# A change to a kernel

A Trainium2 kernel in raw Bass. Each change is traced through the code before it is run; then its result is given, and at the end why.

## The inputs

From the reference program:

~~~python
kernel_name = 'mk_early_fusion_d1_tok_img1024_r4_94aa29'
~~~

The reference program's inputs, by name, type and shape:

~~~text
x: float32 [8, 3, 128, 128]
txt: float32 [8, 77, 256]
L0_tok_Wp: float32 [256, 768]
L0_tok_b: float32 [256]
L0_attn_q_w1: float32 [256, 256]
L0_attn_q_b1: float32 [256]
L0_attn_q_w2: float32 [256, 256]
L0_attn_q_b2: float32 [256]
L0_attn_k_w1: float32 [256, 256]
L0_attn_k_b1: float32 [256]
L0_attn_k_w2: float32 [256, 256]
L0_attn_k_b2: float32 [256]
L0_attn_v_w: float32 [256, 256]
L0_attn_v_b: float32 [256]
L0_attn_g_w: float32 [256, 256]
L0_attn_g_b: float32 [256]
L0_attn_p_w: float32 [256, 256]
L0_attn_p_b: float32 [256]
L0_ffn_Wg: float32 [256, 8]
L0_ffn_W1: float32 [8, 256, 352]
L0_ffn_W2: float32 [8, 256, 352]
L0_ffn_W3: float32 [8, 352, 256]
L0_ffn_Ws1: float32 [256, 704]
L0_ffn_Ws2: float32 [256, 704]
L0_ffn_Ws3: float32 [704, 256]
~~~

## The kernel

This version passes the check below. Parts that the changes do not touch are left out, as marked.

~~~python
from contextlib import ExitStack
import concourse.bass as bass
from concourse import mybir
F32 = mybir.dt.float32
U32 = mybir.dt.uint32
ALU = mybir.AluOpType
ACT = mybir.ActivationFunctionType
AX_X = mybir.AxisListType.X
P = 128
B, CH, IMG = 8, 3, 128
PATCH = 16
NP = (IMG // PATCH) ** 2
NT = 77
N = NP + NT
T = B * N
C = 256
KC = C // P
PD = CH * PATCH * PATCH
# ... lines 19 to 22 left out
E = 8
H = 352
HS = 704
KH = -(-H // P)
KS = -(-HS // P)
NCH = 3
CW = T // NCH
TI = B // 2
TA = TI + B
XS = 8
TF = -(-T // P)
LAST = T - (TF - 1) * P
SLOTS = (2 * T + E * (P - 1)) // P
# ... lines 36 to 38 left out
def rows_of(i):
    return P if i < TF - 1 else LAST
def fused_layer(nc, x, txt, Wp, tok_b, q_w1, q_b1, q_w2, q_b2, k_w1, k_b1, k_w2, k_b2, v_w, v_b,
# ... lines 42 to 46 left out
    with ExitStack() as ctx:
        at = [-(-nc.sbuf_base // 32) * 32]
        def place(name, shape, dt=F32, where=None):
            size = 4
            for n in shape[1:]:
                size *= n
            size = -(-size // 32) * 32
            off = at[0] if where is None else where[0]
            t = nc.alloc_sbuf_tensor_at(name, shape, dt, offset=off)
            if where is None:
                at[0] += size
            else:
                where[0] += size
                assert where[0] <= where[1], (name, where)
            return t
        def sem(name):
            return ctx.enter_context(nc.semaphore(name))
# ... lines 64 to 67 left out
        xst = place("xst", [P, CH, PATCH * IMG // 2], where=under)
        xrs = place("xrs", [P, CH, PATCH * IMG // 2], where=under)
        wpn = place("wpn", [P, KC, PD], where=under)
# ... lines 71 to 74 left out
        wT = place("wT", [P, 7, KC, C])
        xs = place("xs", [P, XS, C], where=[w0, w0 + 4 * KC * C * 4])
        QW1, KW1, VW, GW, QW2, KW2, PW = range(7)
        a0 = at[0]
        xT = place("xT", [P, KC, T])
        q1T = place("q1T", [P, KC, T])
# ... lines 81 to 87 stand in the diff
        lg = place("lg", [P, TF, E], where=over)
        lg2 = place("lg2", [P, TF, E], where=over)
        eq = place("eq", [P, TF, E], where=over)
# ... lines 91 to 97 left out
        dif = place("dif", [P, TF], where=over)
        ex = place("ex", [P, TF], where=over)
        exs = place("exs", [P, TF], where=over)
        cnt = place("cnt", [P, E], where=over)
        cmpt = place("cmpt", [P, E, TF], where=over)
        ntl = place("ntl", [P, E], where=over)
# ... lines 104 to 123 stand in the diff
        over = [g0, at[0]]
        hsT = place("hsT", [P, KS, T], where=over)
        sl_x = place("sl_x", [P, 2, C], where=over)
# ... lines 127 to 130 left out
        sl_y = place("sl_y", [P, 2, C], where=over)
        n0 = at[0]
# ... lines 133 to 143 stand in the diff
        before = place("before", [P, P])
        blocks = place("blocks", [P, KC, P])
# ... lines 146 to 148 left out
        gb = place("gb", [P, C])
        qkb = place("qkb", [P, 2 * C])
        pb = place("pb", [P, C])
        cb = place("cb", [P, 3, KC])
        wg = place("wg", [P, KC, E])
        eps = place("eps", [P, 1])
        empty = place("empty", [P, ROW])
        st = place("st", [P, TA, 6])
        mv = place("mv", [P, TA, 2])
        rs = place("rs", [P, TA])
        rs2 = place("rs2", [P, TA])
# ... lines 160 to 165 left out
        tail = place("tail", [P, SLOTS, ROW - C])
        dg = place("dg", [P, SLOTS])
# ... lines 168 to 173 stand in the diff
        ld_b, ld_ws, ld_we = sem("ld_b"), sem("ld_ws"), sem("ld_we")
        ld_xs = [sem(f"ld_xs{i}") for i in range(TF)]
        ld_hb = sem("ld_hb")
        ld_tail = sem("ld_tail")
        h_out, slot_zero = sem("h_out"), sem("slot_zero")
        mix_out = [sem(f"mix_out{b}") for b in range(B)]
        slot_out, out_init = sem("slot_out"), sem("out_init")
        sl_ld = [sem(f"sl_ld{i}") for i in range(2)]
        sl_add = sem("sl_add")
        k_set, k_ready, k_empty, w3_z = sem("k_set"), sem("k_ready"), sem("k_empty"), sem("w3_z")
        wp_t, wp_c, x_t, x_c = sem("wp_t"), sem("wp_c"), sem("x_t"), sem("x_c")
        xr_a, xr_d = sem("xr_a"), sem("xr_d")
        posb_r, emb, hi_r = sem("posb_r"), sem("emb"), sem("hi_r")
        w_t, w_c = sem("w_t"), sem("w_c")
# ... lines 188 to 195 stand in the diff
        rt, rt_both, rt_pre, rt_dif, rt_ex, rt_done, rt_row = (
            sem(n) for n in ("rt", "rt_both", "rt_pre", "rt_dif", "rt_ex", "rt_done", "rt_row"))
        s_up, s_sil, s_h, s_dn, s_o = (sem(n) for n in ("s_up", "s_sil", "s_h", "s_dn", "s_o"))
        sl_tx, sl_xc, sl_a, sl_b, sl_si, sl_hr, sl_th, sl_hc, sl_yp, sl_yr, sl_d, sl_g = (
            sem(n) for n in ("sl_tx", "sl_xc", "sl_a", "sl_b", "sl_si", "sl_hr", "sl_th", "sl_hc",
                             "sl_yp", "sl_yr", "sl_d", "sl_g"))
        block = ctx.enter_context(nc.Block())
        def cols(u):
            if u < TI:
                return P, slice(u * P, (u + 1) * P)
            return NT, slice(B * NP + (u - TI) * NT, B * NP + (u - TI + 1) * NT)
        def tile_of(gp, j):
            return gp if j == 0 else TI + 2 * gp + j - 1
        def last_batch(i):
            return (i * P + rows_of(i) - 1) // N
        def by_row(t, c):
            return t[:, c, :].rearrange("p (r w k) -> p w r k", w=8, k=PATCH)
# ... lines 213 to 220 stand in the diff
            for b in range((i * P) // N, last_batch(i) + 1):
                q.wait_ge(mix_out[b], 32)
# ... lines 223 to 235 stand in the diff
            sp_.dma_start(wg[:, :, :], Wg.rearrange("(k p) e -> p k e", p=P)).then_inc(ld_wn, 16)
            hv = h_dram.rearrange("(b t) c -> b t c", t=N)
            sp_.dma_start(hv[:, NP:N, :].rearrange("b t c -> b (t c)"), txt.rearrange("b t c -> b (t c)")).then_inc(h_out, 16)
            for i in range(TI):
                sp_.wait_ge(hi_r, i + 1)
                for j in range(2):
# ... lines 242 to 249 stand in the diff
            sp_.wait_ge(xn_t, 6)
            sp_.dma_start(hb[:, 0:TF - 1, :], h_dram[0:(TF - 1) * P, :].rearrange("(i p) c -> p i c", p=P)).then_inc(ld_hb, 16)
            sp_.dma_start(hb[0:LAST, TF - 1, :], h_dram[(TF - 1) * P:T, :]).then_inc(ld_hb, 16)
            sp_.wait_ge(emb, TI)
            sp_.wait_ge(w_t, 7)
            full = H // P
            for e in range(E):
                sp_.dma_start(w12[:, e, :, 0:H], W1[e].rearrange("(k p) h -> p k h", p=P)).then_inc(ld_we, 16)
                sp_.dma_start(w12[:, e, :, H:2 * H], W2[e].rearrange("(k p) h -> p k h", p=P)).then_inc(ld_we, 16)
                sp_.dma_start(w3[:, e, 0:full, :], W3[e, 0:full * P, :].rearrange("(k p) c -> p k c", p=P)).then_inc(ld_we, 16)
                sp_.dma_start(w3[KH * P - H:P, e, full, :], W3[e, full * P:H, :]).then_inc(ld_we, 16)
            mix_rows = mix_dram.rearrange("b (t c) -> (b t) c", c=C)
            loaded = 0
            for b in range(B):
                v = mix_dram[b].rearrange("(h d n) -> d h n", h=HEADS, n=HD)
                r = (b % 2) * NP
                sp_.wait_ge(at_g, 2 * b + 2)
                sp_.dma_start(v[0:NP], ogi[r:r + NP, b % 2, :].rearrange("p (h n) -> p h n", n=HD)).then_inc(mix_out[b], 16)
# ... lines 268 to 273 stand in the diff
            while loaded < TF:
                load_rows(sp_, loaded, mix_rows)
                loaded += 1
            for i in range(TF):
                sp_.wait_ge(s_o, i + 1)
                sp_.dma_start(out2d[i * P:i * P + rows_of(i), :], h2[0:rows_of(i), i, :]).then_inc(out_init, 16)
                if i == 4:
                    sp_.wait_ge(slot_out, 2 * TF * 16)
# ... lines 282 to 294 left out
        def _(pool):
# ... lines 296 to 347 left out
            for s in range(SLOTS):
# ... lines 349 to 351 left out
                pool.indirect_dma_start(
                    out=out2d, out_offset=bass.IndirectOffsetOnAxis(ap=idx[:, s:s + 1], axis=0),
                    in_=sl_y[:, s % 2, :], in_offset=None, bounds_check=T - 1, oob_is_err=False,
                    compute_op=ALU.add).then_inc(sl_add, 16)
            pool.wait_ge(sl_add, SLOTS * 16)
# ... lines 357 to 362 stand in the diff
            for n, w in enumerate((q_b1, k_b1, v_b)):
                act.dma_start(cb[:, n, :], w.rearrange("(k p) -> p k", p=P), allow_slow_non_contiguous=True).then_inc(ld_b, 16)
            act.dma_start(gb[:, :], row(g_b)).then_inc(ld_b, 16)
# ... lines 366 to 376 stand in the diff
            for f in range(7):
                act.wait_ge(w_t, f + 1)
# ... lines 379 to 447 stand in the diff
                               ACT.Copy).then_inc(sl_xc, 1)
            def silu(s, j):
                act.wait_ge(sl_a, s + 1)
                act.activation(sl_s[:, j, :], ps[:, 4 * j, 0:H], ACT.Silu).then_inc(sl_si, 1)
# ... lines 452 to 480 left out
        def _(dve):
# ... lines 482 to 506 left out
            for i in range(TI):
                dve.wait_ge(emb, i + 1)
                dve.tensor_tensor(hI[:, i, :], ps[:, i, 0:C], posb[:, :], ALU.add).then_inc(hi_r, 1)
                dve.wait_ge(hi_r, i + 1)
                dve.bn_stats(st[:, i, :], hI[:, i, :]).then_inc(st_r, 1)
                dve.wait_ge(st_r, 2 + B + i)
                dve.bn_aggr(mv[:, i, :], st[:, i, :]).then_inc(mv_r, 1)
            dve.wait_ge(sd_r, 2)
            dve.reciprocal(rs2[:, 0:TI], rs[:, 0:TI]).then_inc(rs_r, 1)
            dve.wait_ge(rs_r, 2)
# ... lines 517 to 537 stand in the diff
                if b >= 2:
                    dve.wait_ge(at_z, b - 1)
# ... lines 540 to 553 stand in the diff
                if b == 0:
# ... lines 555 to 610 stand in the diff
                steps[0] += 1
                ins.then_inc(rt, 1)
# ... lines 613 to 625 left out
            then(dve.scalar_tensor_tensor(out=lg2[:, :, :].rearrange("p t e -> p (t e)"),
                                          in0=oh1[:, :, :].rearrange("p t e -> p (t e)"), scalar=-BIG,
                                          in1=lg[:, :, :].rearrange("p t e -> p (t e)"), op0=ALU.mult, op1=ALU.add))
# ... lines 629 to 641 stand in the diff
            then(dve.reciprocal(xn2[:, :, C + 1], exs[:, :]))
            then(dve.tensor_tensor(xn2[:, :, C + 2], ex[:, :], xn2[:, :, C + 1], ALU.mult))
# ... lines 644 to 650 stand in the diff
            then(dve.tensor_reduce(ntl[:, :], cmpt[:, :, :], AX_X, ALU.add))
            then(dve.tensor_tensor(cume[:, :, :], e_lt[:, :, :], ntl[:, :].unsqueeze(1).broadcast_to([P, E, E]), ALU.mult))
            then(dve.tensor_reduce(base[:, :], cume[:, :, :], AX_X, ALU.add))
# ... lines 654 to 659 left out
            then(dve.tensor_copy(posu[:, :, :], posf[:, :, :]))
            then(dve.tensor_tensor(cmps[:, :, :], upto[:, :].unsqueeze(1).broadcast_to([P, SLOTS, E]),
                                   slot_no[:, :].unsqueeze(2).broadcast_to([P, SLOTS, E]), ALU.is_le))
# ... lines 663 to 669 stand in the diff
                dve.wait_ge(s_dn, i + 1)
                dve.tensor_tensor(h2[0:n, i, :], ps[0:n, DOWN[i % 4], 0:C], h2[0:n, i, :], ALU.add).then_inc(s_o, 1)
            dve.wait_ge(ld_tail, 16)
            dve.tensor_copy(idx[:, :], tail[:, :, 0]).then_inc(sl_g, 1)
            dve.tensor_tensor(dg[:, :], tail[:, :, 1], tail[:, :, 2], ALU.subtract).then_inc(sl_d, 1)
# ... lines 675 to 699 left out
        def _(pe):
# ... lines 701 to 726 left out
            for f in range(7):
                if f >= 4:
                    pe.wait_ge(w_c, f - 3)
                for k in range(KC):
                    for m in range(KC):
                        ins = pe.transpose(ps[:, 4 + f % 4, k * C + m * P:k * C + (m + 1) * P],
# ... lines 733 to 739 stand in the diff
                    pe.wait_ge(xn_c, f - 3)
                for k in range(KC):
                    for j in range(2):
# ... lines 743 to 774 stand in the diff
                                        start=(k == 0), stop=(k == KC - 1))
                ins.then_inc(sp, 1)
            def gram(b):
# ... lines 778 to 784 stand in the diff
                    ins = pe.matmul(ps[:, b % 2, qc], qk[0:NT, s, 1 + b % 2, kc], qk[0:NT, s, 1 + b % 2, qc],
                                    start=False, stop=True)
# ... lines 787 to 795 stand in the diff
                if b >= 2:
# ... lines 797 to 896 stand in the diff
                    pe.wait_ge(s_o, i - 3)
                for k in range(KS):
                    r = P if k < KS - 1 else HS - k * P
# ... lines 900 to 982 left out
~~~

## The check

Each version is built for the chip and then run in the instruction-level simulator with its race detector on. The run must end, and the outputs must be finite and agree with the reference within bounds. A version can fail by a data race, a semaphore race, a deadlock, NaN or inf, wrong values, a read of memory that it has not written, or a refusal by the build. The simulator fills memory that was never written with NaN and refuses most reads of bytes that still belong to an earlier tile.

## Change 1, to the kernel above

~~~diff
--- before.py
+++ after.py
@@ -81,7 +81,7 @@
         k1T = place("k1T", [P, KC, T])
         vT = place("vT", [P, KC, T])
         over = [a0, at[0]]
-        h2 = place("h2", [P, TF, C], where=over)
+        ws12 = place("ws12", [P, KC, 2 * HS], where=over)
         xn2 = place("xn2", [P, TF, ROW], where=over)
         x2T = place("x2T", [P, KC, T], where=over)
         sil = place("sil", [P, 2, CW], where=over)
@@ -104,20 +104,16 @@
         cume = place("cume", [P, E, E], where=over)
         base = place("base", [P, E], where=over)
         upto = place("upto", [P, E], where=over)
-        cmps = place("cmps", [P, SLOTS, E], where=over)
         esl = place("esl", [P, SLOTS], where=over)
         esu = place("esu", [P, SLOTS], U32, where=over)
-        adr = place("adr", [P, TF, E], where=over)
-        prd = place("prd", [P, 2, TF, E], where=over)
-        posf = place("posf", [P, 2, TF], where=over)
-        posu = place("posu", [P, 2, TF], U32, where=over)
         g0 = at[0]
         g = place("g", [P, TA, C])
         qk = place("qk", [P, 2, 3, 2 * C])
-        spy = place("spy", [P, 2, 2 * C])
-        spa = place("spa", [P, 2, 2 * C])
+        spy = place("spy", [P, 3, 2 * C])
+        spa = place("spa", [P, 3, 2 * C])
         mm2 = place("mm2", [P, 2, C])
-        mz = place("mz", [P, 2, C])
+        zs = place("zs", [P, 2, KC])
+        zr = place("zr", [P, 2, KC])
         mm3 = place("mm3", [P, 2, C])
         ogi = place("ogi", [P, 2, C])
         ogt = place("ogt", [P, 2, C])
@@ -133,11 +129,10 @@
         xn = place("xn", [P, TA, C])
         hI = place("hI", [P, TI, C])
         tx = place("tx", [P, B, C])
-        at[0] += 2048
         over = [n0, at[0]]
-        ws12 = place("ws12", [P, KC, 2 * HS], where=over)
         ws3 = place("ws3", [P, KS, C], where=over)
         hb = place("hb", [P, TF, C], where=over)
+        h2 = place("h2", [P, TF, C], where=over)
         xsT = place("xsT", [P, 2, C])
         ident = place("ident", [P, P])
         ones = place("ones", [P, P])
@@ -168,6 +163,11 @@
         own = place("own", [P, SLOTS])
         gate = place("gate", [P, SLOTS])
         idx = place("idx", [P, SLOTS], U32)
+        cmps = place("cmps", [P, SLOTS, E])
+        adr = place("adr", [P, TF, E])
+        prd = place("prd", [P, 2, TF, E])
+        posf = place("posf", [P, 2, TF])
+        posu = place("posu", [P, 2, TF], U32)
         assert at[0] <= nc.sbuf_usable_end, at[0]
         ps = ctx.enter_context(nc.psum_tensor("ps", [P, 8, 512], F32))
         ld_wp, ld_x, ld_tx, ld_wn = sem("ld_wp"), sem("ld_x"), sem("ld_tx"), sem("ld_wn")
@@ -188,8 +188,8 @@
         st_r, mv_r, sd_r, rs_r, xn_r, xn_t, xn_c = (sem(n) for n in ("st_r", "mv_r", "sd_r", "rs_r", "xn_r", "xn_t", "xn_c"))
         p1, p1_c, pg, pg_b, pg_c = (sem(n) for n in ("p1", "p1_c", "pg", "pg_b", "pg_c"))
         sp, sp_y, sp_a, sp_e, sp_l, sp_q = (sem(n) for n in ("sp", "sp_y", "sp_a", "sp_e", "sp_l", "sp_q"))
-        at_a, at_m, at_m2, at_z, at_zb, at_r, at_m3, at_o, at_g = (
-            sem(n) for n in ("at_a", "at_m", "at_m2", "at_z", "at_zb", "at_r", "at_m3", "at_o", "at_g"))
+        at_a, at_m, at_m2, at_z, at_zs, at_r, at_zb, at_m3, at_o, at_g = (
+            sem(n) for n in ("at_a", "at_m", "at_m2", "at_z", "at_zs", "at_r", "at_zb", "at_m3", "at_o", "at_g"))
         hb_r, xs_t, xs_c, y_p, h2_r, st2, mv2, sd2, rs2_r, n2, n2_t, n2_c, r_l, lg_r, lg_z = (
             sem(n) for n in ("hb_r", "xs_t", "xs_c", "y_p", "h2_r", "st2", "mv2", "sd2", "rs2_r", "n2",
                              "n2_t", "n2_c", "r_l", "lg_r", "lg_z"))
@@ -213,8 +213,12 @@
         def by_patch(t, c):
             return t[:, c, :].rearrange("p (w r k) -> p w r k", w=8, k=PATCH)
         CONSTS = 12
+        P1 = [(c, w, m) for c in range(NCH - 1, -1, -1) for w in range(3) for m in range(KC)]
         BIASES = 10
-        PAIR = (0, 2, 4)
+        PAIR = (2, 6)
+        UPS = [(m, c) for c in range(NCH) for m in range(KS)]
+        GROUPS = [(2 * k, 2 * k + 1) for k in range(TF // 2)] + [(TF - 1,)]
+        EARLY = 2 * (TI - 1)
         DOWN = (0, 1, 2, 3)
         def load_rows(q, i, mix_rows):
             n = rows_of(i)
@@ -223,13 +227,13 @@
             if i >= XS:
                 q.wait_ge(xs_t, i - XS + 1)
             q.dma_start(xs[0:n, i % XS, :], mix_rows[i * P:i * P + n, :]).then_inc(ld_xs[i], 16)
+        def load_x(q, hf):
+            for b in range(B):
+                q.dma_start(xst[hf * 64 + 8 * b:hf * 64 + 8 * b + 8, :, :],
+                            x[b].rearrange("c (n h r) w -> h n c (r w)", h=2, r=PATCH // 2)[hf]).then_inc(ld_x, 16)
         @block.sync
         def _(sp_):
-            sp_.dma_start(wpn[:, :, :], Wp.rearrange("(k p) d -> p k d", p=P)).then_inc(ld_wp, 16)
-            for hf in range(2):
-                for b in range(B):
-                    sp_.dma_start(xst[hf * 64 + 8 * b:hf * 64 + 8 * b + 8, :, :],
-                                  x[b].rearrange("c (n h r) w -> h n c (r w)", h=2, r=PATCH // 2)[hf]).then_inc(ld_x, 16)
+            load_x(sp_, 0)
             sp_.dma_start(tx[0:NT, :, :], txt.rearrange("b t c -> t b c")).then_inc(ld_tx, 16)
             for n, w in enumerate((q_w1, k_w1, v_w, g_w, q_w2, k_w2, p_w)):
                 sp_.dma_start(wnat[:, n, :, :], w.rearrange("(k p) c -> p k c", p=P)).then_inc(ld_wn, 16)
@@ -242,8 +246,6 @@
                     sp_.dma_start(hv[2 * i + j, 0:NP, :], hI[j * NP:(j + 1) * NP, i, :]).then_inc(h_out, 16)
             sp_.wait_ge(xn_t, 6)
             sp_.wait_ge(h_out, 16 * (1 + B))
-            for n, w in enumerate((Ws1, Ws2)):
-                sp_.dma_start(ws12[:, :, n * HS:(n + 1) * HS], w.rearrange("(k p) h -> p k h", p=P)).then_inc(ld_ws, 16)
             full = HS // P
             sp_.dma_start(ws3[:, 0:full, :], Ws3[0:full * P, :].rearrange("(k p) c -> p k c", p=P)).then_inc(ld_ws, 16)
             sp_.dma_start(ws3[0:HS - full * P, full, :], Ws3[full * P:HS, :]).then_inc(ld_ws, 16)
@@ -268,6 +270,10 @@
                 sp_.dma_start(v[NP:N], ogt[0:NT, b % 2, :].rearrange("p (h n) -> p h n", n=HD)).then_inc(mix_out[b], 16)
                 if b == 0:
                     continue
+                if b == B - 2:
+                    sp_.wait_ge(sp, 3 * TI)
+                    for n, w in enumerate((Ws1, Ws2)):
+                        sp_.dma_start(ws12[:, :, n * HS:(n + 1) * HS], w.rearrange("(k p) h -> p k h", p=P)).then_inc(ld_ws, 16)
                 while last_batch(loaded) < b:
                     load_rows(sp_, loaded, mix_rows)
                     loaded += 1
@@ -357,6 +363,8 @@
         @block.scalar
         def _(act):
             row = lambda a: a.partition_broadcast(P)
+            act.dma_start(wpn[:, :, :], Wp.rearrange("(k p) d -> p k d", p=P)).then_inc(ld_wp, 16)
+            load_x(act, 1)
             for j in range(2):
                 act.dma_start(posb[j * NP:(j + 1) * NP, :], pos).then_inc(ld_b, 16)
             act.dma_start(tokb[:, :], row(tok_b)).then_inc(ld_b, 16)
@@ -366,11 +374,11 @@
             act.dma_start(qkb[:, 0:C], row(q_b2)).then_inc(ld_b, 16)
             act.dma_start(qkb[:, C:2 * C], row(k_b2)).then_inc(ld_b, 16)
             act.dma_start(pb[:, :], row(p_b)).then_inc(ld_b, 16)
-            act.wait_ge(ld_x, 32 * B)
-            act.activation(by_patch(xrs, 1), by_row(xst, 1), ACT.Copy).then_inc(xr_a, 1)
             for f in range(3):
                 act.wait_ge(wp_t, f + 1)
                 act.activation(wpT[:, 2 * f:2 * f + 2, :], ps[:, f, :].rearrange("p (a c) -> p a c", a=2), ACT.Copy).then_inc(wp_c, 1)
+            act.wait_ge(ld_x, 32 * B)
+            act.activation(by_patch(xrs, 1), by_row(xst, 1), ACT.Copy).then_inc(xr_a, 1)
             act.wait_ge(k_ready, CONSTS)
             act.wait_ge(mv_r, B)
             act.activation(rs[:, TI:TA], mv[:, TI:TA, 1], ACT.Sqrt, bias=eps[:, 0:1]).then_inc(sd_r, 1)
@@ -379,69 +387,81 @@
                 act.activation(wT[:, f, :, :], ps[:, 4 + f % 4, :].rearrange("p (a c) -> p a c", a=2), ACT.Copy).then_inc(w_c, 1)
             act.wait_ge(mv_r, TA)
             act.activation(rs[:, 0:TI], mv[:, 0:TI, 1], ACT.Sqrt, bias=eps[:, 0:1]).then_inc(sd_r, 1)
-            for f in range(6):
+            def xn_copy(f):
                 act.wait_ge(xn_t, f + 1)
                 w = 2 * NT if f < 4 else 2 * P
                 c0 = B * NP + f * w if f < 4 else (f - 4) * w
                 act.activation(xT[:, :, c0:c0 + w], ps[:, f % 4, :].rearrange("p (k c) -> p k c", k=KC)[:, :, 0:w], ACT.Copy).then_inc(xn_c, 1)
-            n = 0
-            for w, dst in enumerate((q1T, k1T, vT)):
-                for c in range(NCH):
-                    for m in range(KC):
-                        act.wait_ge(p1, n + 1)
-                        act.activation(dst[:, m, c * CW:(c + 1) * CW], ps[:, 4 + n % 4, 0:CW], ACT.Gelu,
-                                       bias=cb[:, w, m:m + 1]).then_inc(p1_c, 1)
-                        n += 1
+            for f in range(4):
+                xn_copy(f)
+            def soft(v):
+                r, _c = cols(tile_of(v // 3, v % 3))
+                act.wait_ge(sp_y, v + 1)
+                if v >= 3:
+                    act.wait_ge(sp_q, v - 2)
+                act.activation(spa[0:r, v % 3, :], spy[0:r, v % 3, :], ACT.Abs).then_inc(sp_a, 1)
+                act.wait_ge(sp_a, v + 1)
+                act.activation(spa[0:r, v % 3, :], spa[0:r, v % 3, :], ACT.Exp, scale=-1.0).then_inc(sp_e, 1)
+                act.wait_ge(sp_e, v + 1)
+                act.activation(spa[0:r, v % 3, :], spa[0:r, v % 3, :], ACT.Ln, bias=1.0).then_inc(sp_l, 1)
+            def mix_copy(k):
+                act.wait_ge(xs_t, k + 1)
+                if k >= 1:
+                    act.wait_ge(y_p, k)
+                n = len(GROUPS[k])
+                act.activation(xsT[:, 0:n, :], ps[:, 6, 0:n * C].rearrange("p (a c) -> p a c", c=C), ACT.Copy).then_inc(xs_c, 1)
+            for n, (c, w, m) in enumerate(P1):
+                if n == 0:
+                    act.wait_ge(ld_b, 16 * BIASES)
+                if n == len(P1) // NCH:
+                    xn_copy(4)
+                    xn_copy(5)
+                act.wait_ge(p1, n + 1)
+                act.activation((q1T, k1T, vT)[w][:, m, c * CW:(c + 1) * CW], ps[:, 4 + n % 4, 0:CW], ACT.Gelu,
+                               bias=cb[:, w, m:m + 1]).then_inc(p1_c, 1)
+            act.preload_act_table_set("natural_log_exp_and_others")
+            for v in range(3):
+                soft(v)
             for u in range(TA):
                 act.wait_ge(pg_b, u + 1)
                 r, _c = cols(u)
                 act.activation(g[0:r, u, :], g[0:r, u, :], ACT.Gelu).then_inc(pg_c, 1)
-            def soft(v):
-                r, _c = cols(tile_of(v // 3, v % 3))
-                act.wait_ge(sp_y, v + 1)
-                if v >= 2:
-                    act.wait_ge(sp_q, v - 1)
-                act.activation(spa[0:r, v % 2, :], spy[0:r, v % 2, :], ACT.Abs).then_inc(sp_a, 1)
-                act.wait_ge(sp_a, v + 1)
-                act.activation(spa[0:r, v % 2, :], spa[0:r, v % 2, :], ACT.Exp, scale=-1.0).then_inc(sp_e, 1)
-                act.wait_ge(sp_e, v + 1)
-                act.activation(spa[0:r, v % 2, :], spa[0:r, v % 2, :], ACT.Ln, bias=1.0).then_inc(sp_l, 1)
             act.preload_act_table_set("natural_log_exp_and_others")
-            for v in range(3):
-                soft(v)
             for gp in range(TI):
                 if gp + 1 < TI:
-                    soft(3 * gp + 3)
-                for b in (2 * gp, 2 * gp + 1):
-                    act.wait_ge(at_z, b + 1)
-                    act.activation(mz[:, b % 2, :], ps[:, 2 + b % 2, 0:C], ACT.Copy, bias=float(C - 1)).then_inc(at_zb, 1)
-                if gp + 1 < TI:
-                    soft(3 * gp + 4)
-                    soft(3 * gp + 5)
-            for k in range(TF + 3):
-                if k < TF:
-                    act.wait_ge(xs_t, k + 1)
-                    if k >= 2:
-                        act.wait_ge(y_p, k - 1)
-                    act.activation(xsT[:, k % 2, :], ps[:, k % 2, 0:C], ACT.Copy).then_inc(xs_c, 1)
-                i = k - 1
-                if 0 <= i < TF:
-                    act.wait_ge(mv2, i + 1)
-                    act.activation(rs[:, i:i + 1], mv[:, i, 1:2], ACT.Sqrt, bias=eps[:, 0:1]).then_inc(sd2, 1)
-                i = k - 3
-                if 0 <= i < TF:
-                    n = rows_of(i)
-                    act.wait_ge(n2_t, i + 1)
-                    act.activation(x2T[:, :, i * P:i * P + n], ps[:, 4 + i % 2, 0:C].rearrange("p (k c) -> p k c", k=KC)[:, :, 0:n],
-                                   ACT.Copy).then_inc(n2_c, 1)
-            act.wait_ge(rt_dif, 1)
-            act.activation(ex[:, :], dif[:, :], ACT.Exp).then_inc(rt_ex, 1)
-            for v in range(KS * NCH):
-                m = P if v // NCH < KS - 1 else HS - (KS - 1) * P
+                    for j in range(3):
+                        soft(3 * gp + 3 + j)
+                if gp >= 1:
+                    mix_copy(gp - 1)
+            def deviations(i0, i1):
+                act.wait_ge(mv2, i1)
+                act.activation(rs[:, i0:i1], mv[:, i0:i1, 1], ACT.Sqrt, bias=eps[:, 0:1]).then_inc(sd2, 1)
+            def x2_copy(i):
+                n = rows_of(i)
+                act.wait_ge(n2_t, i + 1)
+                act.activation(x2T[:, :, i * P:i * P + n], ps[:, i % 2, 0:C].rearrange("p (k c) -> p k c", k=KC)[:, :, 0:n],
+                               ACT.Copy).then_inc(n2_c, 1)
+            def silu_up(v):
+                m = P if UPS[v][0] < KS - 1 else HS - (KS - 1) * P
                 act.wait_ge(s_up, v + 1)
                 if v >= 2:
                     act.wait_ge(s_h, v - 1)
-                act.activation(sil[0:m, v % 2, :], ps[0:m, PAIR[v % 3], 0:CW], ACT.Silu).then_inc(s_sil, 1)
+                act.activation(sil[0:m, v % 2, :], ps[0:m, PAIR[v % 2], 0:CW], ACT.Silu).then_inc(s_sil, 1)
+            act.wait_ge(at_o, B)
+            deviations(0, EARLY)
+            for i in range(EARLY):
+                x2_copy(i)
+            mix_copy(TI - 1)
+            mix_copy(TI)
+            deviations(EARLY, TF)
+            for v in range(KS):
+                silu_up(v)
+            for i in range(EARLY, TF):
+                x2_copy(i)
+            act.wait_ge(rt_dif, 1)
+            act.activation(ex[:, :], dif[:, :], ACT.Exp).then_inc(rt_ex, 1)
+            for v in range(KS, len(UPS)):
+                silu_up(v)
             def x_copy(s, j):
                 act.wait_ge(sl_tx, s + 1)
                 act.activation(sl_xT[:, j, :].rearrange("p (k c) -> p k c", k=KC), ps[:, 4 * j:4 * j + 2, 384:512],
@@ -517,21 +537,19 @@
             for u in range(TI):
                 dve.tensor_scalar(xn[:, u, :], hI[:, u, :], mv[:, u, 0:1], rs2[:, u:u + 1],
                                   ALU.subtract, ALU.mult).then_inc(xn_r, 1)
-            for u in range(TA):
-                r, _c = cols(u)
-                dve.wait_ge(pg, u + 1)
-                dve.tensor_tensor(g[0:r, u, :], ps[0:r, u % 4, 0:C], gb[0:r, :], ALU.add).then_inc(pg_b, 1)
             def soft_in(v):
                 r, _c = cols(tile_of(v // 3, v % 3))
                 dve.wait_ge(sp, v + 1)
-                dve.tensor_tensor(spy[0:r, v % 2, :], ps[0:r, 4 + v % 2, :], qkb[0:r, :], ALU.add).then_inc(sp_y, 1)
+                if v >= 3:
+                    dve.wait_ge(sp_q, v - 2)
+                dve.tensor_tensor(spy[0:r, v % 3, :], ps[0:r, 4 + v % 2, :], qkb[0:r, :], ALU.add).then_inc(sp_y, 1)
             def soft_out(v):
                 r, _c = cols(tile_of(v // 3, v % 3))
                 dve.wait_ge(sp_l, v + 1)
                 if v >= 6:
                     dve.wait_ge(at_a, 2 * (v // 3 - 1))
-                dve.scalar_tensor_tensor(out=qk[0:r, (v // 3) % 2, v % 3, :], in0=spy[0:r, v % 2, :], scalar=0.0,
-                                         in1=spa[0:r, v % 2, :], op0=ALU.max, op1=ALU.add).then_inc(sp_q, 1)
+                dve.scalar_tensor_tensor(out=qk[0:r, (v // 3) % 2, v % 3, :], in0=spy[0:r, v % 3, :], scalar=0.0,
+                                         in1=spa[0:r, v % 3, :], op0=ALU.max, op1=ALU.add).then_inc(sp_q, 1)
             def masked(b):
                 j = b % 2
                 dve.wait_ge(at_a, b + 1)
@@ -540,14 +558,20 @@
                 dve.tensor_tensor(mm2[:, j, :], ps[:, j, 0:C], blocks[:, :, :].rearrange("p k c -> p (k c)"), ALU.mult).then_inc(at_m, 1)
                 dve.wait_ge(at_m, b + 1)
                 dve.tensor_tensor(mm2[:, j, :], mm2[:, j, :], ident2[:, :, :].rearrange("p k c -> p (k c)"), ALU.add).then_inc(at_m2, 1)
+            def inverses(gp):
+                for j in range(2):
+                    dve.wait_ge(at_z, 2 * gp + j + 1)
+                    dve.tensor_scalar(zs[:, j, :], ps[:, j, C:C + KC], float(C - 1), None, ALU.add).then_inc(at_zs, 1)
+                dve.wait_ge(at_zs, 2 * gp + 2)
+                if gp:
+                    dve.wait_ge(at_zb, 2 * gp)
+                dve.reciprocal(zr[:, :, :], zs[:, :, :]).then_inc(at_r, 1)
             def scaled(b):
                 j = b % 2
                 dve.wait_ge(at_zb, b + 1)
-                dve.reciprocal(mz[:, j, :], mz[:, j, :]).then_inc(at_r, 1)
-                dve.wait_ge(at_r, b + 1)
                 if b >= 2:
                     dve.wait_ge(at_o, b - 1)
-                dve.tensor_tensor(mm3[:, j, :], mm2[:, j, :], mz[:, j, :], ALU.mult).then_inc(at_m3, 1)
+                dve.tensor_tensor(mm3[:, j, :], ps[:, j, C:2 * C], mm2[:, j, :], ALU.mult).then_inc(at_m3, 1)
             def gate_mix(b):
                 j, r = b % 2, (b % 2) * NP
                 dve.wait_ge(at_o, b + 1)
@@ -555,56 +579,79 @@
                     dve.wait_ge(pg_c, TA)
                 if b >= 2:
                     dve.wait_ge(mix_out[b - 2], 32)
-                dve.tensor_tensor(ogi[r:r + NP, j, :], ps[r:r + NP, 6 + j, 0:C], g[r:r + NP, b // 2, :], ALU.mult).then_inc(at_g, 1)
-                dve.tensor_tensor(ogt[0:NT, j, :], ps[0:NT, 6 + j, C:2 * C], g[0:NT, TI + b, :], ALU.mult).then_inc(at_g, 1)
-            soft_in(0)
-            soft_in(1)
-            soft_out(0)
-            soft_in(2)
-            soft_out(1)
-            soft_out(2)
+                dve.tensor_tensor(ogi[r:r + NP, j, :], ps[r:r + NP, 2 + j, 0:C], g[r:r + NP, b // 2, :], ALU.mult).then_inc(at_g, 1)
+                dve.tensor_tensor(ogt[0:NT, j, :], ps[0:NT, 2 + j, C:2 * C], g[0:NT, TI + b, :], ALU.mult).then_inc(at_g, 1)
+            def stream(k):
+                dve.wait_ge(y_p, k + 1)
+                for a, i in enumerate(GROUPS[k]):
+                    n = rows_of(i)
+                    dve.wait_ge(hb_r, i + 1)
+                    dve.tensor_tensor(h2[0:n, i, :], ps[0:n, 7, a * C:(a + 1) * C], hb[0:n, i, :], ALU.add).then_inc(h2_r, 1)
+                for i in GROUPS[k]:
+                    n = rows_of(i)
+                    dve.wait_ge(h2_r, i + 1)
+                    dve.bn_stats(st[0:n, i, :], h2[0:n, i, :]).then_inc(st2, 1)
+                for i in GROUPS[k]:
+                    n = rows_of(i)
+                    dve.wait_ge(st2, i + 1)
+                    dve.bn_aggr(mv[0:n, i, :], st[0:n, i, :]).then_inc(mv2, 1)
+            def normed(k, i0, i1):
+                dve.wait_ge(sd2, k + 1)
+                dve.reciprocal(rs2[:, i0:i1], rs[:, i0:i1]).then_inc(rs2_r, 1)
+                dve.wait_ge(rs2_r, k + 1)
+                for i in range(i0, i1):
+                    n = rows_of(i)
+                    dve.tensor_scalar(xn2[0:n, i, 0:C], h2[0:n, i, :], mv[0:n, i, 0:1], rs2[0:n, i:i + 1],
+                                      ALU.subtract, ALU.mult).then_inc(n2, 1)
+            for v in range(3):
+                soft_in(v)
+            for u in range(TA):
+                r, _c = cols(u)
+                dve.wait_ge(pg, u + 1)
+                dve.tensor_tensor(g[0:r, u, :], ps[0:r, u % 4, 0:C], gb[0:r, :], ALU.add).then_inc(pg_b, 1)
+                if u % 2 and u // 2 < 3:
+                    soft_out(u // 2)
             for gp in range(TI):
                 more = gp + 1 < TI
+                v = 3 * gp + 3
                 masked(2 * gp)
                 masked(2 * gp + 1)
                 if more:
-                    soft_in(3 * gp + 3)
-                    soft_out(3 * gp + 3)
+                    soft_in(v)
+                inverses(gp)
+                if more:
+                    soft_in(v + 1)
+                    soft_out(v)
                 scaled(2 * gp)
                 scaled(2 * gp + 1)
                 if more:
-                    soft_in(3 * gp + 4)
-                    soft_in(3 * gp + 5)
+                    soft_in(v + 2)
+                    soft_out(v + 1)
                 gate_mix(2 * gp)
                 gate_mix(2 * gp + 1)
                 if more:
-                    soft_out(3 * gp + 4)
-                    soft_out(3 * gp + 5)
+                    soft_out(v + 2)
+                if gp >= 1:
+                    stream(gp - 1)
             dve.wait_ge(at_o, B)
             dve.memset(lg[:, :, :], 0.0).then_inc(lg_z, 1)
-            for i in range(TF + 3):
-                if i < TF:
-                    n = rows_of(i)
-                    dve.wait_ge(y_p, i + 1)
-                    dve.wait_ge(hb_r, i + 1)
-                    dve.tensor_tensor(h2[0:n, i, :], ps[0:n, 2 + i % 2, 0:C], hb[0:n, i, :], ALU.add).then_inc(h2_r, 1)
-                    dve.wait_ge(h2_r, i + 1)
-                    dve.bn_stats(st[0:n, i, :], h2[0:n, i, :]).then_inc(st2, 1)
-                    dve.wait_ge(st2, i + 1)
-                    dve.bn_aggr(mv[0:n, i, :], st[0:n, i, :]).then_inc(mv2, 1)
-                k = i - 1
-                if 0 <= k < TF:
-                    n = rows_of(k)
-                    dve.wait_ge(sd2, k + 1)
-                    dve.reciprocal(rs2[:, k:k + 1], rs[:, k:k + 1]).then_inc(rs2_r, 1)
-                    dve.wait_ge(rs2_r, k + 1)
-                    dve.tensor_scalar(xn2[0:n, k, 0:C], h2[0:n, k, :], mv[0:n, k, 0:1], rs2[0:n, k:k + 1],
-                                      ALU.subtract, ALU.mult).then_inc(n2, 1)
+            normed(0, 0, EARLY)
+            stream(TI - 1)
+            stream(TI)
+            normed(1, EARLY, TF)
+            def shared_h(v):
+                m, c = UPS[v]
+                r = P if m < KS - 1 else HS - m * P
+                dve.wait_ge(s_sil, v + 1)
+                dve.tensor_tensor(hsT[0:r, m, c * CW:(c + 1) * CW], sil[0:r, v % 2, :], ps[0:r, PAIR[v % 2] + 1, 0:CW],
+                                  ALU.mult).then_inc(s_h, 1)
+            for v in range(KS):
+                shared_h(v)
             dve.wait_ge(lg_z, 1)
             dve.wait_ge(r_l, TF)
             full = (TF - 1) * E
-            dve.tensor_copy(lg[:, 0:TF - 1, :], ps[:, 6, 0:full].rearrange("p (t e) -> p t e", e=E)).then_inc(lg_r, 1)
-            dve.tensor_copy(lg[0:LAST, TF - 1, :], ps[0:LAST, 6, full:full + E]).then_inc(lg_r, 1)
+            dve.tensor_copy(lg[:, 0:TF - 1, :], ps[:, 4, 0:full].rearrange("p (t e) -> p t e", e=E)).then_inc(lg_r, 1)
+            dve.tensor_copy(lg[0:LAST, TF - 1, :], ps[0:LAST, 4, full:full + E]).then_inc(lg_r, 1)
             dve.wait_ge(lg_r, 2)
             steps = [0]
             def then(ins, s=rt):
@@ -629,13 +676,7 @@
             best(lg2, m2, mx2, oh2)
             dve.tensor_tensor(both[:, :, :], oh1[:, :, :], oh2[:, :, :], ALU.add).then_inc(rt_both, 1)
             dve.tensor_tensor(dif[:, :], m2[:, :], m1[:, :], ALU.subtract).then_inc(rt_dif, 1)
-            def shared_h(v):
-                m, c = v // NCH, v % NCH
-                r = P if m < KS - 1 else HS - m * P
-                dve.wait_ge(s_sil, v + 1)
-                dve.tensor_tensor(hsT[0:r, m, c * CW:(c + 1) * CW], sil[0:r, v % 2, :], ps[0:r, PAIR[v % 3] + 1, 0:CW],
-                                  ALU.mult).then_inc(s_h, 1)
-            for v in range(4):
+            for v in range(KS, KS + 4):
                 shared_h(v)
             dve.wait_ge(rt_ex, 1)
             then(dve.tensor_scalar(exs[:, :], ex[:, :], 1.0, None, ALU.add))
@@ -644,7 +685,7 @@
             then(dve.tensor_scalar(xn2[:, :, C + 3], mx1[:, :], -1.0, float(E), ALU.mult, ALU.add))
             then(dve.tensor_copy(xn2[:, :, C], tok_no[:, :]))
             dve.wait_ge(rt_pre, 1)
-            pre = ps[:, 7, 0:(TF + 1) * E].rearrange("p (t e) -> p t e", e=E)
+            pre = ps[:, 5, 0:(TF + 1) * E].rearrange("p (t e) -> p t e", e=E)
             then(dve.tensor_copy(cnt[:, :], pre[:, TF, :]))
             then(dve.tensor_tensor(cmpt[:, :, :], cnt[:, :].unsqueeze(2).broadcast_to([P, E, TF]),
                                    tile_at[:, :].unsqueeze(1).broadcast_to([P, E, TF]), ALU.is_gt))
@@ -663,7 +704,7 @@
             then(dve.tensor_reduce(esl[:, :], cmps[:, :, :], AX_X, ALU.add))
             then(dve.tensor_scalar(esl[:, :], esl[:, :], float(E - 1), None, ALU.min))
             dve.tensor_copy(esu[:, :], esl[:, :]).then_inc(rt_done, 1)
-            for v in range(4, KS * NCH):
+            for v in range(KS + 4, len(UPS)):
                 shared_h(v)
             for i in range(TF):
                 n = rows_of(i)
@@ -733,7 +774,7 @@
                                            wnat[:, f, m, k * P:(k + 1) * P], ident[:, :])
                 ins.then_inc(w_t, 1)
             pe.wait_ge(hi_r, TI)
-            for f in range(6):
+            def xn_turn(f):
                 r, u0, s = (NT, TI + 2 * f, 2 * f + 2) if f < 4 else (P, 2 * (f - 4), B + 2 * (f - 4) + 2)
                 pe.wait_ge(xn_r, s)
                 if f >= 4:
@@ -743,32 +784,27 @@
                         ins = pe.transpose(ps[:, f % 4, k * C + j * r:k * C + (j + 1) * r],
                                            xn[0:r, u0 + j, k * P:(k + 1) * P], ident[0:r, 0:r])
                 ins.then_inc(xn_t, 1)
-            pe.wait_ge(xn_c, 6)
+            for f in range(4):
+                xn_turn(f)
             pe.wait_ge(w_c, 7)
-            n = 0
-            for w in (QW1, KW1, VW):
-                for c in range(NCH):
-                    for m in range(KC):
-                        if n >= 4:
-                            pe.wait_ge(p1_c, n - 3)
-                        for k in range(KC):
-                            ins = pe.matmul(ps[:, 4 + n % 4, 0:CW], wT[:, w, k, m * P:(m + 1) * P],
-                                            xT[:, k, c * CW:(c + 1) * CW], start=(k == 0), stop=(k == KC - 1))
-                        ins.then_inc(p1, 1)
-                        n += 1
-            for u in range(TA):
-                r, cs = cols(u)
-                if u >= 4:
-                    pe.wait_ge(pg_b, u - 3)
+            for n, (c, w, m) in enumerate(P1):
+                if n == 0:
+                    pe.wait_ge(xn_c, 4)
+                if n == len(P1) // NCH:
+                    xn_turn(4)
+                    xn_turn(5)
+                    pe.wait_ge(xn_c, 6)
+                if n >= 4:
+                    pe.wait_ge(p1_c, n - 3)
                 for k in range(KC):
-                    ins = pe.matmul(ps[0:r, u % 4, 0:C], xT[:, k, cs], wT[:, GW, k, :], start=(k == 0), stop=(k == KC - 1))
-                ins.then_inc(pg, 1)
+                    ins = pe.matmul(ps[:, 4 + n % 4, 0:CW], wT[:, w, k, m * P:(m + 1) * P],
+                                    xT[:, k, c * CW:(c + 1) * CW], start=(k == 0), stop=(k == KC - 1))
+                ins.then_inc(p1, 1)
             def layer2(v):
                 u = tile_of(v // 3, v % 3)
                 r, cs = cols(u)
                 if v >= 2:
                     pe.wait_ge(sp_y, v - 1)
-                    pe.wait_ge(sp_q, v - 1)
                 for n, (src, w) in enumerate(((q1T, QW2), (k1T, KW2))):
                     for k in range(KC):
                         ins = pe.matmul(ps[0:r, 4 + v % 2, n * C:(n + 1) * C], src[:, k, cs], wT[:, w, k, :],
@@ -778,7 +814,7 @@
                 s, r = (b // 2) % 2, (b % 2) * NP
                 pe.wait_ge(sp_q, 3 * (b // 2) + 3)
                 if b >= 2:
-                    pe.wait_ge(at_m, b - 1)
+                    pe.wait_ge(at_m3, b - 1)
                 for m in range(KC):
                     qc, kc = slice(m * P, (m + 1) * P), slice(C + m * P, C + (m + 1) * P)
                     pe.matmul(ps[:, b % 2, qc], qk[r:r + NP, s, 0, kc], qk[r:r + NP, s, 0, qc], start=True, stop=False)
@@ -787,9 +823,16 @@
                 ins.then_inc(at_a, 1)
             def sums(b):
                 pe.wait_ge(at_m2, b + 1)
-                if b >= 2:
-                    pe.wait_ge(at_zb, b - 1)
-                pe.matmul(ps[:, 2 + b % 2, 0:C], ones[:, :], mm2[:, b % 2, :], start=True, stop=True).then_inc(at_z, 1)
+                for m in range(KC):
+                    ins = pe.matmul(ps[:, b % 2, C + m:C + m + 1], mm2[:, b % 2, m * P:(m + 1) * P], ones[:, 0:1],
+                                    start=True, stop=True)
+                ins.then_inc(at_z, 1)
+            def spread(b):
+                pe.wait_ge(at_r, b // 2 + 1)
+                for m in range(KC):
+                    ins = pe.matmul(ps[:, b % 2, C + m * P:C + (m + 1) * P], zr[:, b % 2, m:m + 1].broadcast_to([P, P]),
+                                    ident[:, :], start=True, stop=True)
+                ins.then_inc(at_zb, 1)
             def mixed(b):
                 r = (b % 2) * NP
                 pe.wait_ge(at_m3, b + 1)
@@ -797,100 +840,125 @@
                     pe.wait_ge(at_g, 2 * (b - 1))
                 for m in range(KC):
                     cs = slice(m * P, (m + 1) * P)
-                    pe.matmul(ps[r:r + NP, 6 + b % 2, cs], vT[:, m, b * NP:(b + 1) * NP], mm3[:, b % 2, cs], start=True, stop=True)
+                    pe.matmul(ps[r:r + NP, 2 + b % 2, cs], vT[:, m, b * NP:(b + 1) * NP], mm3[:, b % 2, cs], start=True, stop=True)
                 for m in range(KC):
                     cs = slice(m * P, (m + 1) * P)
-                    ins = pe.matmul(ps[0:NT, 6 + b % 2, C + m * P:C + (m + 1) * P], vT[:, m, cols(TI + b)[1]],
+                    ins = pe.matmul(ps[0:NT, 2 + b % 2, C + m * P:C + (m + 1) * P], vT[:, m, cols(TI + b)[1]],
                                     mm3[:, b % 2, cs], start=True, stop=True)
                 ins.then_inc(at_o, 1)
-            pe.wait_ge(p1_c, 18)
+            def project(k):
+                for a, i in enumerate(GROUPS[k]):
+                    n = rows_of(i)
+                    pe.wait_ge(ld_xs[i], 16)
+                    if k >= 1:
+                        pe.wait_ge(xs_c, k)
+                    for c in range(KC):
+                        ins = pe.transpose(ps[:, 6, a * C + c * P:a * C + c * P + n], xs[0:n, i % XS, c * P:(c + 1) * P], ident[0:n, 0:n])
+                    if n < P:
+                        for c in range(KC):
+                            ins = pe.transpose(ps[:, 6, c * P + n:(c + 1) * P], xs[0:P - n, i % XS, c * P:(c + 1) * P],
+                                               ident[0:P - n, 0:P - n])
+                ins.then_inc(xs_t, 1)
+                pe.wait_ge(xs_c, k + 1)
+                if k >= 1:
+                    pe.wait_ge(h2_r, GROUPS[k][0])
+                for a, i in enumerate(GROUPS[k]):
+                    n = rows_of(i)
+                    for c in range(KC):
+                        ins = pe.matmul(ps[0:n, 7, a * C:(a + 1) * C], xsT[:, a, c * P:c * P + n], wT[:, PW, c, :],
+                                        start=(c == 0), stop=(c == KC - 1))
+                ins.then_inc(y_p, 1)
+            def turn2(i):
+                n = rows_of(i)
+                pe.wait_ge(n2, i + 1)
+                if i >= 2:
+                    pe.wait_ge(n2_c, i - 1)
+                for c in range(KC):
+                    ins = pe.transpose(ps[:, i % 2, c * P:c * P + n], xn2[0:n, i, c * P:(c + 1) * P], ident[0:n, 0:n])
+                ins.then_inc(n2_t, 1)
+            def route(i):
+                n = rows_of(i)
+                pe.wait_ge(n2_c, i + 1)
+                for c in range(KC):
+                    ins = pe.matmul(ps[0:n, 4, i * E:(i + 1) * E], x2T[:, c, i * P:i * P + n], wg[:, c, :],
+                                    start=(c == 0), stop=(c == KC - 1))
+                ins.then_inc(r_l, 1)
+            pe.wait_ge(p1_c, len(P1))
             for v in range(3):
                 layer2(v)
+            for u in range(TA):
+                r, cs = cols(u)
+                if u >= 4:
+                    pe.wait_ge(pg_b, u - 3)
+                for k in range(KC):
+                    ins = pe.matmul(ps[0:r, u % 4, 0:C], xT[:, k, cs], wT[:, GW, k, :], start=(k == 0), stop=(k == KC - 1))
+                ins.then_inc(pg, 1)
             pe.wait_ge(pg_b, TA)
             for gp in range(TI):
                 more = gp + 1 < TI
+                v = 3 * gp + 3
                 gram(2 * gp)
                 gram(2 * gp + 1)
                 if more:
-                    layer2(3 * gp + 3)
+                    layer2(v)
                 sums(2 * gp)
                 sums(2 * gp + 1)
                 if more:
-                    layer2(3 * gp + 4)
-                    layer2(3 * gp + 5)
+                    layer2(v + 1)
+                spread(2 * gp)
+                spread(2 * gp + 1)
+                if more:
+                    layer2(v + 2)
                 mixed(2 * gp)
                 mixed(2 * gp + 1)
-            pe.wait_ge(at_m, B)
-            pe.wait_ge(at_zb, B)
-            pe.wait_ge(at_g, 2 * B)
+                if gp >= 1:
+                    project(gp - 1)
+            pe.wait_ge(at_m3, B)
             pe.wait_ge(sp_y, 3 * TI)
-            for k in range(TF + 4):
-                if k < TF:
-                    n = rows_of(k)
-                    pe.wait_ge(ld_xs[k], 16)
-                    if k >= 2:
-                        pe.wait_ge(xs_c, k - 1)
-                    for c in range(KC):
-                        ins = pe.transpose(ps[:, k % 2, c * P:c * P + n], xs[0:n, k % XS, c * P:(c + 1) * P], ident[0:n, 0:n])
-                    if n < P:
-                        for c in range(KC):
-                            ins = pe.transpose(ps[:, k % 2, c * P + n:(c + 1) * P], xs[0:P - n, k % XS, c * P:(c + 1) * P], ident[0:P - n, 0:P - n])
-                    ins.then_inc(xs_t, 1)
-                i = k - 1
-                if 0 <= i < TF:
-                    n = rows_of(i)
-                    pe.wait_ge(xs_c, i + 1)
-                    if i >= 2:
-                        pe.wait_ge(h2_r, i - 1)
-                    for c in range(KC):
-                        ins = pe.matmul(ps[0:n, 2 + i % 2, 0:C], xsT[:, i % 2, c * P:c * P + n], wT[:, PW, c, :],
-                                        start=(c == 0), stop=(c == KC - 1))
-                    ins.then_inc(y_p, 1)
-                i = k - 3
-                if 0 <= i < TF:
-                    n = rows_of(i)
-                    pe.wait_ge(n2, i + 1)
-                    if i >= 2:
-                        pe.wait_ge(n2_c, i - 1)
-                    for c in range(KC):
-                        ins = pe.transpose(ps[:, 4 + i % 2, c * P:c * P + n], xn2[0:n, i, c * P:(c + 1) * P], ident[0:n, 0:n])
-                    ins.then_inc(n2_t, 1)
-                i = k - 4
-                if 0 <= i < TF:
-                    n = rows_of(i)
-                    pe.wait_ge(n2_c, i + 1)
-                    for c in range(KC):
-                        ins = pe.matmul(ps[0:n, 6, i * E:(i + 1) * E], x2T[:, c, i * P:i * P + n], wg[:, c, :],
-                                        start=(c == 0), stop=(c == KC - 1))
-                    ins.then_inc(r_l, 1)
+            for i in range(EARLY + 1):
+                if i < EARLY:
+                    turn2(i)
+                if i >= 1:
+                    route(i - 1)
+            project(TI - 1)
+            project(TI)
             def shared_up(v):
-                m, c = v // NCH, v % NCH
+                m, c = UPS[v]
                 r = P if m < KS - 1 else HS - m * P
-                if v >= 3:
-                    pe.wait_ge(s_h, v - 2)
+                if v >= 2:
+                    pe.wait_ge(s_h, v - 1)
                 for n in range(2):
                     for k in range(KC):
-                        ins = pe.matmul(ps[0:r, PAIR[v % 3] + n, 0:CW], ws12[:, k, n * HS + m * P:n * HS + m * P + r],
+                        ins = pe.matmul(ps[0:r, PAIR[v % 2] + n, 0:CW], ws12[:, k, n * HS + m * P:n * HS + m * P + r],
                                         x2T[:, k, c * CW:(c + 1) * CW], start=(k == 0), stop=(k == KC - 1))
                 ins.then_inc(s_up, 1)
             pe.wait_ge(ld_ws, 16 * 4)
-            pe.wait_ge(h2_r, TF)
-            for v in range(3):
+            pe.wait_ge(at_g, 2 * B)
+            for v in range(KS):
+                if v == 1:
+                    pe.wait_ge(h2_r, TF)
+                shared_up(v)
+            for i in range(EARLY, TF):
+                turn2(i)
+            for i in range(EARLY, TF):
+                route(i)
+            for v in range(KS, KS + 3):
                 shared_up(v)
             pe.wait_ge(rt_both, 1)
             full = (TF - 1) * E
             flat = both[:, :, :].rearrange("p t e -> p (t e)")
-            pe.matmul(ps[:, 7, 0:full], before[:, :], flat[:, 0:full], start=True, stop=False, skip_group_check=True)
-            pe.matmul(ps[:, 7, full:full + E], before[0:LAST, :], flat[0:LAST, full:full + E], start=False, stop=False, skip_group_check=True)
+            pe.matmul(ps[:, 5, 0:full], before[:, :], flat[:, 0:full], start=True, stop=False, skip_group_check=True)
+            pe.matmul(ps[:, 5, full:full + E], before[0:LAST, :], flat[0:LAST, full:full + E], start=False, stop=False, skip_group_check=True)
             for t in range(TF):
                 n = rows_of(t)
-                ins = pe.matmul(ps[:, 7, (t + 1) * E:(TF + 1) * E], ones[0:n, :],
+                ins = pe.matmul(ps[:, 5, (t + 1) * E:(TF + 1) * E], ones[0:n, :],
                                 both[0:n, t, :].unsqueeze(1).broadcast_to([n, TF - t, E]),
                                 start=False, stop=(t == TF - 1), skip_group_check=True)
             ins.then_inc(rt_pre, 1)
-            for v in range(3, KS * NCH):
+            for v in range(KS + 3, len(UPS)):
                 shared_up(v)
-            pe.wait_ge(s_h, KS * NCH)
+            pe.wait_ge(s_h, len(UPS))
+            pe.wait_ge(n2_c, TF)
             for i in range(TF):
                 n = rows_of(i)
                 if i >= 4:
~~~

### Trace

1. The hunks, in order.
   - SBUF places: `ws12` takes h2's place over `a0`. `h2` goes behind `hb` over `n0`. `cmps`, `adr`, `prd`, `posf`, `posu` become private. `spy`/`spa` get 3 slots. `zs`/`zr` replace `mz`. The 2048-byte pad goes.
   - Names: `at_zs`, `P1`, `PAIR = (2, 6)`, `UPS`, `GROUPS`, `EARLY = 6`.
   - sync: half of the x load and `wpn` move to scalar; the ws12 load moves to `b == B - 2`.
   - scalar: the wp copies precede xr; xn copies split 4 + 2; new P1 order, `soft` in 3 slots, `mix_copy`, `deviations`, `x2_copy`, `silu_up`.
   - vector: `inverses`, `scaled` from PSUM, `stream`, `normed`, new order.
   - tensor: `xn_turn`, P1, `sums`, `spread`, mixed on banks 2/3, `project` on 6/7, `turn2` on 0/1, `route` on 4, counts on 5.

2. Places over `n0`. xn is 12288 bytes, hI 4096, tx 8192: 24576. ws3 6144 + hb 9216 + h2 9216 = 24576, so `where[0] <= where[1]` holds with equality. h2 occupies 15360..24575, that is hI tile 3 and tx. Is hI still being read by the `h_out` DMA when stream(0) writes h2? The hb load follows `sp_.wait_ge(h_out, 16 * (1 + B))` and `xn_t` 6, and stream waits `hb_r`. The pool lines that raise hb_r are left out; a sum from hb must follow its load. Closed by that chain.

3. Places over `a0`. xT, q1T, k1T, vT are 9024 bytes each, 36096 in all. ws12 is 2·1408·4 = 11264: all of xT and 2240 bytes of q1T. Its DMA waits `sp_.wait_ge(sp, 3 * TI)`, 12, the last layer2. Earlier matmuls (P1, gate) precede it on the tensor engine, and the Trainium skill says matmuls complete in program order. xn2 begins at 11264 and is written after `dve.wait_ge(at_o, B)`. x2T and sil lie in k1T/vT; x2_copy follows `act.wait_ge(at_o, B)`. The region grows by 11264 − 9216 − (800+288+576+96+96) = 192 bytes; its full sum, and the total to `sbuf_usable_end` (about +1920), need left-out lines.

4. ld_x still totals 16 DMAs, 256 = 32·B, waited only at the full count. ACT's wp copies now precede `xr_a`; a cycle would need the tensor queue to wait xr_a before the wp transposes, whose lines are left out. ld_b counts 2+1+3+1+2+1 = 10 DMAs, matching BIASES.

5. P1 and xn. c = 2 uses columns 752..1127; text columns 512..1127 are filled by f = 0..3, and `pe.wait_ge(xn_c, 4)` stands at n = 0. At n = 6, c = 1 begins at column 376, after turns 4, 5 and `xn_c` 6. ACT runs xn_copy(4), (5) at its own n = 6, after retiring n = 5. The tensor queue has issued n = 5 by then, needing p1_c 2. No cycle. Turns 4, 5 use banks 0, 1 behind xn_c 1, 2.

6. Softplus slots. Does soft_in(3) overwrite spy slot 0 too soon? It waits sp_q 1, raised by soft_out(0) in the gate loop at u = 1. soft(3) waits the same before spa. layer2(v) drops its sp_q wait; its bank 4 + v%2 is read only by soft_in, covered by sp_y v−1. Before the loop ACT does soft(0..2), then the gate Gelu; the vector queue does soft_in(0..2), then the gates. No loop there.

7. Attention, gp = 0. sums(0) writes columns 256, 257 of bank 0 after at_m2 1, so masked(0) has read the bank. The product lhsT.T @ rhs gives on partition i the sum of mm2 column mP+i. inverses adds 255, waits at_zs 2, and takes the reciprocal. spread waits at_r 1 and computes Σ zr[k]·ident[k,n] = zr[n] on every partition, the divisor that the old ones matmul gave. scaled(b) multiplies after at_zb b+1. `start=True` in spread clears bits, not data, as the Trainium skill states on PSUM, and the gram data has been read anyway. The stationary operand broadcasts in the free dimension only, dim 0 keeping 128 partitions.

8. Attention, gp = 1 and 3. gram(2) waits at_m3 1, so bank 0 columns 256.. are read before overwrite. zr rewriting waits at_zb 2. mm3 keeps its at_o wait. mixed(7) waits at_g 12, then banks 2/3 are free of gate_mix(5). Zs rewriting at gp = 1 follows gram's at_m3 wait, later on the vector queue than the previous reciprocal.

9. Can project(0) at gp = 1 deadlock? It needs xs tiles 0, 1. Tile 1 (rows to 255, batch 1) is loaded by sync at b = 2, needing at_g 6, gate_mix(2), hence mixed(2), which the tensor queue issues before project(0). project(1) needs tile 3, loaded at b = 4 (at_g 10, mixed(4)). project(2) needs tile 5, loaded at b = 6 (at_g 14, mixed(6)), after the sp 12 wait, already met. ACT issues soft(6..8) before mix_copy(0), and soft_out(8) precedes stream(0). All cycles close.

10. project counts. Bank 6 reuse waits xs_c k; xsT overwrite waits y_p k; bank 7 waits h2_r 2, 4, 6, 8. Group 4: tile 8 has 104 rows, the fill transposes use 24 rows, so mix_copy reads 256 written columns. Its slot 0 load waits xs_t 1, now covering tiles 0, 1: enough.

11. Late normalisation. deviations(0, 6) waits mv2 6, from stream(0..2). ACT then copies x2 0..5 and does mix_copy(3), (4); the tensor queue routes 0..5, then project(3), (4); vector does normed(0), stream(3), (4), normed(1). The orders agree. deviations(6, 9) reads mv tile 8 on 128 partitions, including 104..127; the earlier `mv[:, TI:TA, 1]` read covers those same bytes, and stats writes of that time have left-out initialisation. These extra lanes do not enter xn2, written at 0:n.

12. Shared MLP. v = 0..5 is c = 0, columns 0..375, tiles 0..2: n2_c 6 is already waited. Banks 2/3 follow at_g 16; bank 6 follows xs_c 5 in project(4); bank 7 follows h2_r 9 at v = 1. v = 6..8 (c = 1, to column 751, tile 5) and c = 2 follow route(8). shared_up(8) waits s_h 7, shared_h(6), which vector reaches after rt_dif without rt_pre; shared_h(9) needs up(9), issued after the rt_both matmuls, which depend only on rt_both. Bank 5 counts follow sp_y 12. Down uses banks 0..3 after s_h 18 and n2_c 9. Closed.

13. hsT, 27072 bytes over g, qk and part of spy, is written after at_o 8, when gram and the gates have finished, and gate_mix is covered by `pe.wait_ge(at_g, 2 * B)` before shared_up, whose s_up leads to the s_sil that shared_h waits.

14. No fault follows from the printed lines. The riskiest new access is ws12 landing on xT and q1T while attention still runs, closed by `sp_.wait_ge(sp, 3 * TI)`. What remains uncertain is the left-out wp order, the space total and pool waits. The forecast is a pass.

Verdict before the run: it passes the check (chance of passing: 77 in 100).

### Result

The version passed the check.

## Why change 1 passed

A near version deadlocked:

~~~text
DeadlockException: Deadlock detected!
simulate(): machine quiescent with 35 timeline(s) still parked — deadlock:
  core 0 I-1022: parked on SemWait { wait: SyncWait { sync_type: semaphore, id: 160, ant_name: Some("sp"), wait_mode: sem_ge_imm, wait_value: Some(1), wait_reg: None }, receive_overhead_ns: 7 }
  core 0 I-1611: parked on SemWait { wait: SyncWait { sync_type: semaphore, id: 156, ant_name: Some("p1_c"), wait_mode: sem_ge_imm, wait_value: Some(1), wait_reg: None }, receive_overhead_ns: 29 }
[cut]
~~~

From that version to this one:

~~~diff
--- before.py
+++ after.py
@@ -388,9 +388,11 @@
             act.wait_ge(mv_r, TA)
             act.activation(rs[:, 0:TI], mv[:, 0:TI, 1], ACT.Sqrt, bias=eps[:, 0:1]).then_inc(sd_r, 1)
-            for f in range(6):
+            def xn_copy(f):
                 act.wait_ge(xn_t, f + 1)
                 w = 2 * NT if f < 4 else 2 * P
                 c0 = B * NP + f * w if f < 4 else (f - 4) * w
                 act.activation(xT[:, :, c0:c0 + w], ps[:, f % 4, :].rearrange("p (k c) -> p k c", k=KC)[:, :, 0:w], ACT.Copy).then_inc(xn_c, 1)
+            for f in range(4):
+                xn_copy(f)
             def soft(v):
                 r, _c = cols(tile_of(v // 3, v % 3))
@@ -412,4 +414,7 @@
                 if n == 0:
                     act.wait_ge(ld_b, 16 * BIASES)
+                if n == len(P1) // NCH:
+                    xn_copy(4)
+                    xn_copy(5)
                 act.wait_ge(p1, n + 1)
                 act.activation((q1T, k1T, vT)[w][:, m, c * CW:(c + 1) * CW], ps[:, 4 + n % 4, 0:CW], ACT.Gelu,
~~~

The likeliest place to break is the split of the xn turns. The tensor queue now issues `xn_turn(4)` and `xn_turn(5)` at `n == len(P1) // NCH`, which is n = 6. By then n = 4 and n = 5 have waited `pe.wait_ge(p1_c, n - 3)`, that is p1_c 1 and 2, and only the scalar queue's Gelu loop raises p1_c. So the scalar queue must reach that loop before it waits for xn_t 5.

It does: `xn_copy` runs only for f = 0..3 first, which satisfies `pe.wait_ge(xn_c, 4)`. Copies 4 and 5 stand inside the loop at n = 6, after Gelus 0..5, so p1_c can reach 6 first.

In the near version `for f in range(6)` copied all six turns before the loop. Its message shows a wait for p1_c 1, which is the tensor queue's wait at n = 4. The scalar queue was then likely parked on xn_t 5; its entry lies in the cut. The wait for sp 1 is `soft_in(0)` on the vector queue, a consequence, because no layer2 was issued.

The deciding rule comes from the code: a wait blocks its queue, so the scalar queue must place copies 4 and 5 after Gelus 0 and 1, which the tensor queue needs to reach n = 6, and before its own wait for p1 7.

The trace in hindsight. The forecast was right. Step 5 decided it: it ran both queues to n = 6 and found that n = 5 needs only p1_c 2 while the scalar queue retires Gelus 0..5 before copying turns 4 and 5. One phrase of step 7 is wrong: spread gives the reciprocal of the column sum plus 255, not the divisor that the old ones matmul gave, which was the bare sum before the 255 and the reciprocal; the conclusion stands, because scaled multiplies by it. The recounted numbers hold, among them 24576 bytes over `n0`, the 192-byte growth over `a0`, the total of 1920 and at_g 6, 10 and 14 in step 9. Steps 2, 3, 4 and 11 rested partly on left-out lines: the pool's hb_r, the space total, the wp order and the initial statistics. The pass settles those doubts for the build and the simulator; the chip was not run.

To carry over. When a change moves some producer steps into the middle of the producer's own loop, check that the consumer's copies move into its loop too, late enough for the producer to reach that trip and before the consumer's own wait for what the producer issues behind them, by counting which of the loop's own semaphores the producer needs to reach that trip.
